# A change to a kernel

A Trainium2 kernel in raw Bass. Each change is traced through the code before it is run; then its result is given, and at the end why.

## The inputs

From the reference program:

~~~python
kernel_name = 'mk_seq_preln_d4_jaxref_r8_7c16f6'
~~~

The reference program's inputs, by name, type and shape:

~~~text
L0_attn_x: float32 [8, 512, 128]
L0_attn_W1: float32 [128, 384]
L0_attn_b1: float32 [384]
L0_attn_W2: float32 [128, 128]
L0_attn_b2: float32 [128]
L0_ffn_macro_w: float32 [128, 4]
L0_ffn_micro_w: float32 [4, 128, 2]
L0_ffn_gate_w: float32 [8, 128, 256]
L0_ffn_up_w: float32 [8, 128, 256]
L0_ffn_down_w: float32 [8, 256, 128]
L1_attn_w_qkv: float32 [128, 384]
L1_attn_b_qkv: float32 [384]
L1_attn_w_proj: float32 [128, 128]
L1_attn_b_proj: float32 [128]
L1_ffn_router_w: float32 [128, 8]
L1_ffn_w1: float32 [8, 128, 512]
L1_ffn_b1: float32 [8, 512]
L1_ffn_w2: float32 [8, 512, 128]
L1_ffn_b2: float32 [8, 128]
L2_attn_W_qkv: float32 [384, 128]
L2_attn_W_o: float32 [128, 128]
L2_ffn_w_gate: int32 [384, 128]
L2_ffn_w_up: int32 [384, 128]
L2_ffn_w_down: int32 [128, 384]
L3_attn_wq: float32 [128, 128]
L3_attn_w_down: float32 [128, 64]
L3_attn_wk_up: float32 [64, 128]
L3_attn_wv_up: float32 [64, 128]
L3_attn_wo: float32 [128, 128]
L3_ffn_gate_w: float32 [128, 8]
L3_ffn_w1: float32 [8, 128, 512]
L3_ffn_b1: float32 [8, 512]
L3_ffn_w2: float32 [8, 512, 128]
L3_ffn_b2: float32 [8, 128]
~~~

## The kernel

This version passes the check below. Parts that the changes do not touch are left out, as marked.

~~~python
from contextlib import ExitStack
import numpy as np
import concourse.bass as bass
from concourse import mybir
F32 = mybir.dt.float32
BF16 = mybir.dt.bfloat16
U16 = mybir.dt.uint16
I32 = mybir.dt.int32
U32 = mybir.dt.uint32
ALU = mybir.AluOpType
ACT = mybir.ActivationFunctionType
AX = mybir.AxisListType
# ... lines 13 to 20 left out
def _layout():
    at = 0
# ... lines 23 to 31 left out
    ]:
        COLS[name] = (at, n)
        at += n
    return at
# ... lines 36 to 40 left out
    def wait_ge(self, sem, value):
        if value > self.known.get(sem.name, 0):
            self.known[sem.name] = value
            self.eng.wait_ge(sem, value)
class Steps:
    def __init__(self, sem):
        self.sem, self.now = sem, 0
# ... lines 48 to 51 left out
def bc(ap, axis, shape):
    return ap.unsqueeze(axis).broadcast_to(shape)
def lanes(pieces, gap):
    order = {}
    for engine in ("PE", "DVE", "ACT", "POOL", "SP"):
        rows = [(at[engine] + gap * b, k, name, b) for k, (name, at) in enumerate(pieces) if engine in at for b in range(B)]
# ... lines 58 to 86 left out
    for engine, text in texts.items():
# ... lines 88 to 234 left out
UNITS = {"l0a_n": 1, "l0_q": 1, "l0_kv": 1, "l0_st": 1, "l0_sc0": 2, "l0_sc1": 2, "l0_o": 1, "l0_pj": 1,
         "g0_up": 2, "g3_up": 2, "m1_up": 2,
# ... lines 237 to 245 left out
FILL = (ORDER0["PE"] + ORDER1["PE"] + [("m1_up", e) for e in range(NEXP)]
        + ORDER2["PE"] + [("g3_up", s) for s in range(SLOTS[3])])
LN = ("l0a_n", "l0f_n", "l1a_n", "l1f_n", "l2a_n", "l2f_n", "l3a_n", "l3f_n")
XT_READ = {"l0a_n": ("l0_q", "l0_kv"), "l0f_n": ("l0t_r",), "l1a_n": ("l1_q", "l1_kv"), "l1f_n": ("l1t_r",), "l2a_n": ("l2_q", "l2_v"),
           "l2f_n": ("l2f_0", "l2f_1", "l2f_2"), "l3a_n": ("l3_q", "l3_lat"), "l3f_n": ("l3t_r",)}
LNSET = {"l0a_n": (0, 0), "l1a_n": (0, B), "l2a_n": (0, 2 * B), "l0f_n": (1, 0), "l1f_n": (1, B), "l2f_n": (1, 2 * B),
         "l3a_n": (2, 0), "l3f_n": (3, 0)}
TAIL0 = {"l0f_n": 0, "l1f_n": B, "l3f_n": 2 * B}
def ln_at(key):
    k, first = LNSET[key[0]]
    return k, first + key[1]
def tail_no(name, b):
    return TAIL0[name] + b
def count_units():
    out, at, uses = {}, {3: 0, 4: 0}, [0] * 4
# ... lines 261 to 269 stand in the diff
SEMS = (["bar", "cst_in", "later_in", "zero0", "zero1", "zero3", "w1_in", "f2_in", "b2_in", "rows_in", "out_done",
         "pe_step", "dve_step", "act_step", "pool_step", "hb_clear",
         "bias_done", "stk0", "stk1", "max_row0", "max_row1",
         "pv0", "pv1", "og_out0", "og_out1",
         "logits_on", "hot", "tsub", "texp", "slots", "scatter0", "scatter1", "y0_in", "y1_in", "mixed",
         "tab", "pattern", "g_half", "gx0", "gx1", "gx2", "gx3", "gw0", "gw1", "gw2", "gw3", "turned", "gT", "g_act", "g_down", "g_y", "g_tok",
         "y_out0", "y_out1", "y_out2", "y_out3", "rope", "tanh", "padded", "q1_neg", "k1_neg", "q1_exp", "k1_exp", "q1_in", "q1_on", "k1_on",
         "mx0", "mx1", "m_tok", "y1_rows", "m_turn", "mT", "m_down", "m_out0", "m_out1", "m_y"]
        + [f"{n}{k}" for n in ("stats", "rstd", "xn_done") for k in range(4)]
        + [f"{n}{k}" for n in ("hi", "rest", "mid", "low", "max_hi", "max_mid", "max_low") for k in range(2)]
        + [f"x_in{b}" for b in range(8)] + [f"filled{u}" for u in range(4)] + [f"drained{u}" for u in range(4)])
def build(nc, inp, out):
    with ExitStack() as ctx:
        def sb(name, shape, dt=F32):
            return ctx.enter_context(nc.sbuf_tensor(name, shape, dt))
        PE, V, A, G, S = nc.tensor, nc.vector, nc.scalar, nc.gpsimd, nc.sync
        sem = {n: ctx.enter_context(nc.semaphore(n)) for n in SEMS}
# ... lines 287 to 296 left out
        XT = sb("XT", [128, 2, 576])
# ... lines 298 to 306 left out
        MW = sb("MW", [128, 8192])
# ... lines 308 to 317 left out
        tc4 = sb("tc4", [128, 4, D])
        oT4 = sb("oT4", [128, 4, D])
        hb2 = sb("hb2", [128, 3, T])
        mx = [sb(f"mx{i}", [128, 2, 8, 4]) for i in range(2)]
        rden = sb("rden", [128, 4 * H])
        cb = sb("cb", [128, 864], BF16)
        rt = sb("rt", [128, 1024])
        xr = [sb(f"xr{i}", [128, 4, 132]) for i in range(3)]
        hota = sb("hota", [128, NT, 8])
        gate = sb("gate", [128, NT])
        sidu = sb("sidu", [128, NT], U32)
        gidu = sb("gidu", [128, NT], U32)
        run = sb("run", [128, 8])
        tab = sb("tab", [128, 3, 23])
# ... lines 332 to 337 stand in the diff
        ps = ctx.enter_context(nc.psum_tensor("ps", [128, 8, 512], F32))
        def w(name):
            o, n = COLS[name]
            return W[:, o:o + n]
        ident = w("ident")
        identb = cb[:, 0:128]
        def dram(name, shape):
            return nc.dram_tensor(name, shape, F32, kind="Internal").ap()
        xs = {0: dram("xs0", (4 * 4096 + TS, 132)), 1: dram("xs1", (8192, 132)), 3: dram("xs3", (8 * 4096 + TS, 132))}
        ys = {0: dram("ys0", (4097 + 8 * 128, 128)), 1: dram("ys1", (4097 + 8 * 128, 128)), 3: out}
        IDC, NOBODY = 128, 65536.0
        zf = hb2[:, :, :].rearrange("p j t -> p (j t)")
        def zero_pieces():
            rows = []
# ... lines 352 to 360 left out
        def unit(key, k=0):
            u, n = UNIT[key[0], key[1], k]
            return u, n, ps[:, 2 * u:2 * u + 2, :].rearrange("p a n -> p (a n)")
        def after(key, k=0):
# ... lines 365 to 402 left out
        kvms = [rt[:, 144 * k:144 * k + 144] for k in range(4)]
        vflat = [Vp[k][:, :, :, :].rearrange("p c h e -> p (c h e)") for k in range(2)]
        q1 = [qf[k][:, :] for k in range(2)] + [vflat[k][:, 0:512] for k in range(2)]
        k1 = ktok + [vflat[k][:, 512:1024].rearrange("p (t d) -> p t d", t=4) for k in range(2)]
        l1v = [spl[i][:, :, :].rearrange("p k t -> p (k t)").bitcast(F32)[:, 0:516].rearrange("p (t n) -> p t n", t=4) for i in range(2)]
        l1v += [vflat[k][:, 1024:1540].rearrange("p (t n) -> p t n", t=4) for k in range(2)]
        yg1 = hb2[:, 0, :].rearrange("p (t d) -> p t d", t=4)
        rdens = [rden[:, 16 * k:16 * k + 16] for k in range(4)]
        mw1 = MW[:, 0:4096].rearrange("p (e f) -> p e f", e=8)
        mw2 = MW[:, 4096:8192].rearrange("p (c d) -> p c d", c=32)
        f2o = COLS["l0_kv"][0]
        f2 = W[:, f2o:f2o + 1152]
        b2v = XT[:, :, :].rearrange("p a t -> p (a t)")[:, 0:1024]
# ... lines 416 to 421 stand in the diff
        P2 = [MW[:, 4096 + 2048 * k:6144 + 2048 * k] for k in range(2)]
        P3 = [MW[:, 2048 * k:2048 * k + 2048] for k in range(2)]
        opb = [[tmpA[:, 1024 * l + 512 * k:1024 * l + 512 * k + 512].rearrange("p (g q) -> p g q", g=4) for k in range(2)] for l in range(2)]
        tcs = [tco[:, 2 * l, :, :] for l in range(2)]
        ots = [tco[:, 2 * l + 1, :, :] for l in range(2)]
        eye64 = cb[:, 128:192]
        mM = cb[:, 192:480].rearrange("p (v k) -> p v k", v=3)
        mE = cb[:, 480:864].rearrange("p (v k) -> p v k", v=3)
        QORD, KORD = [0, 0, 0, 1, 1, 2], [0, 1, 2, 0, 1, 0]
        STACK = [224, 224]
        def col(h):
            return 1024 * (h // 8) + 512 * (h % 2), h % 8 // 2
        rope_t = rt[:, 0:512]
# ... lines 435 to 461 left out
        def pe_program(e):
            e = Seat(e)
            bars = 0
            def barrier():
                nonlocal bars
                bars += 1
                PE.drain().then_inc(sem["bar"], 1)
                e.wait_ge(sem["bar"], 5 * bars)
# ... lines 470 to 532 left out
            for name, b in ORDER0["PE"]:
# ... lines 534 to 561 left out
                elif name in ("l0_sc0", "l0_sc1"):
# ... lines 563 to 567 left out
                    for pp in range(2):
                        for c in range(2):
                            at = 128 * (2 * r + pp) + 64 * c
                            for g in range(4):
                                u, n, p = unit((name, b), g // 2)
                                o = 512 * (g % 2) + 256 * pp
                                m = PE.matmul(p[64 * c:64 * c + 64, o:o + 256], l0_kt[i][32 * g:32 * g + 32, at:at + 64],
                                              l0_qm[i][32 * g:32 * g + 32, :, at:at + 64], start=True, stop=True,
# ... lines 576 to 612 left out
            def g0_turn(s):
                e.wait_ge(gx[s % 4], 16 * (s // 4 + 1))
                e.wait_ge(sem["gT"], s)
                for v in range(2):
                    m = PE.transpose(ps[:, 6, 128 * v:128 * v + 128], xst0[s % 4][:, v, 0:128], ident)
# ... lines 618 to 631 left out
            def g0_down(s):
# ... lines 633 to 636 left out
                for v in range(2):
                    for j in range(4):
                        at = 256 * v + 128 * (j // 2)
                        m = PE.matmul(ps[:, 7, at:at + 128], h[:, j, 128 * v:128 * v + 128], wt_[:, 1024 + 128 * j:1152 + 128 * j],
# ... lines 641 to 691 left out
                        m = PE.matmul(p[:, 128 * t:128 * t + 128], oT4[:, t, :], w("l1_proj"), start=True, stop=True)
                    m.then_inc(filled[u], 1)
                elif name == "l1t_r":
                    route(1, b)
                elif name == "l1t_c":
                    count(1, b)
            barrier()
            def m_turn(x):
                e.wait_ge(mxs[x % 2], 16 * (x // 2 + 1))
                e.wait_ge(sem["mT"], x)
                for v in range(4):
                    m = PE.transpose(ps[:, 6, 128 * v:128 * v + 128], xst1[x % 2][:, v, 0:128], ident)
                m.then_inc(sem["m_turn"], 1)
# ... lines 705 to 716 stand in the diff
                    m_turn(x + 1)
                e.wait_ge(sem["mT"], x + 1)
                for k in range(2):
                    u, n, p = unit(("m1_up", x), k)
                    e.wait_ge(drained[u], n)
                    for jj in range(2):
                        j = 2 * k + jj
                        m = PE.matmul(p[:, 512 * jj:512 * jj + 512], mw1[:, x, 128 * j:128 * j + 128], xsT1[x % 2], start=True, stop=True)
                    m.then_inc(filled[u], 1)
                if x > 0:
                    m_down(x - 1)
            m_down(NEXP - 1)
            barrier()
            for name, b in ORDER2["PE"]:
# ... lines 731 to 748 left out
                elif name[:4] == "l2_m":
                    t = int(name[4])
                    for half in range(2):
                        u, n, p = unit((name, b), half)
                        e.wait_ge(drained[u], n)
                        for r in range(4):
                            v = 0 if t == 0 and r == 0 else (2 if t == 3 and r == 3 else 1)
                            for k in range(2):
                                PE.matmul(p[32 * r:32 * r + 32, 512 * k:512 * k + 384], eye64[64 * k:64 * k + 64, 0:32],
                                          bc(mM[64 * k:64 * k + 64, v, :], 1, [64, 4, 96]), start=True, stop=False,
                                          tile_position=(64 * k, 32 * r), skip_group_check=True)
                        e.wait_ge(stk[0], STACK[0] * (b + 1))
                        for s in range(4):
                            for r in range(4):
                                at = 128 * t + 32 * r
                                for k in range(2):
                                    m = PE.matmul(p[32 * r:32 * r + 32, 512 * k + 96 * s:512 * k + 96 * s + 96],
                                                  Q2[64 * k:64 * k + 64, 4 * half + s, at:at + 32], K2[64 * k:64 * k + 64, 4 * half + s, at:at + 96],
# ... lines 767 to 770 left out
                elif name[:4] == "l2_e":
                    t = int(name[4])
                    for half in range(2):
                        u, n, p = unit((name, b), half)
                        e.wait_ge(drained[u], n)
                        for c in range(2):
                            v = 0 if 2 * t + c == 0 else (2 if 2 * t + c == 7 else 1)
                            for k in range(2):
                                PE.matmul(p[:, 512 * k + 256 * c:512 * k + 256 * c + 256], mE[64 * k:64 * k + 64, v, :],
                                          bc(eye64[64 * k:64 * k + 64, :], 1, [64, 4, 64]), start=(c == 0), stop=False,
                                          tile_position=(64 * k, 0), skip_group_check=True)
                        e.wait_ge(max_row[0], 96 * (b + 1))
                        for c in range(2):
                            at = 128 * t + 64 * c
                            for s in range(4):
                                for k in range(2):
                                    o = 512 * k + 256 * c + 64 * s
                                    m = PE.matmul(p[:, o:o + 64], K2[64 * k:64 * k + 64, 4 * half + s, at:at + 128], Q2[64 * k:64 * k + 64, 4 * half + s, at:at + 64],
                                                  start=False, stop=True, tile_position=(64 * k, 0), skip_group_check=True)
                        m.then_inc(filled[u], 1)
                elif name[:4] == "l2_o":
# ... lines 792 to 797 left out
                    for c in range(2):
                        for h in range(H):
                            g, j = h // 4, h % 4
                            at = 128 * g + 64 * c
                            o = col(h)[0] + 256 * c + 64 * col(h)[1]
                            m = PE.matmul(ps[32 * j:32 * j + 16, 6, at:at + 64], Vp[0][:, 2 * t + c, h, :], P2[t % 2][:, o:o + 64],
# ... lines 804 to 871 left out
                elif name[:4] == "l3_b":
# ... lines 873 to 880 left out
                    for h in range(H):
                        g, j = h // 4, h % 4
                        m = PE.matmul(ps[32 * j:32 * j + 16, 7, 128 * g:128 * g + 128], Vp[1][:, 4 * i + kt, h, :],
# ... lines 884 to 891 left out
            def grouped3():
                wts, hts, xst, xsT, ysb = gviews(3)
                NS, s0 = SLOTS[3], SLOT0[3]
                def turn_x(s):
                    e.wait_ge(gx[s % 4], 16 * (RING0[3][s % 4] + s // 4 + 1))
                    e.wait_ge(sem["gT"], s0 + s)
                    for v in range(2):
                        m = PE.transpose(ps[:, 6, 128 * v:128 * v + 128], xst[s % 4][:, v, 0:128], ident)
                    m.then_inc(sem["turned"], 1)
                def down(s):
# ... lines 902 to 905 left out
                    for v in range(2):
                        for j in range(4):
                            m = PE.matmul(ps[:, 7, 256 * v:256 * v + 128], h[:, j, 128 * v:128 * v + 128], wt_[:, 512 + 128 * j:640 + 128 * j],
# ... lines 909 to 928 left out
        def dve_program(e):
# ... lines 930 to 932 left out
            def barrier():
                nonlocal bars
                bars += 1
                V.drain().then_inc(sem["bar"], 1)
                e.wait_ge(sem["bar"], 5 * bars)
# ... lines 938 to 982 left out
            def best(L, b):
# ... lines 984 to 993 left out
                own.end(V.tensor_tensor(out=t0, in0=src, in1=bc(top, 2, [128, 4, E]), op=ALU.is_equal))
                settled()
                own.end(V.tensor_tensor(out=t0, in0=t0, in1=bc(w("first")[:, 0:E], 1, [128, 4, E]), op=ALU.mult))
# ... lines 997 to 999 left out
                V.tensor_tensor(out=hot, in0=t0, in1=bc(r2, 2, [128, 4, E]), op=ALU.is_equal).then_inc(sem["hot"], 1)
            def weights(L, b):
# ... lines 1002 to 1009 left out
                if L == 0:
# ... lines 1011 to 1024 left out
                    own.end(V.tensor_tensor(out=d, in0=d, in1=bc(rs[:, 2, :], 2, [128, 4, 4]), op=ALU.mult))
# ... lines 1026 to 1032 left out
                else:
                    V.tensor_tensor(out=rb[:, 1, :, :], in0=lg[:, :, 0:8], in1=bc(rs[:, 0, :], 2, [128, 4, 8]),
# ... lines 1035 to 1065 left out
            def index(L, b):
# ... lines 1067 to 1074 left out
                if L == 1:
                    kp = rb[:, 6, :, :]
                    own.end(V.tensor_tensor(out=kp, in0=v, in1=bc(w("lim"), 1, [128, 4, 8]), op=ALU.is_lt))
# ... lines 1078 to 1118 left out
            def tables0():
                NS, NB = SLOTS[0], 4 * B
# ... lines 1121 to 1126 left out
                own.end(V.tensor_tensor(out=four(cnt), in0=runs0, in1=bc(w("run0"), 1, [128, B, 4]), op=ALU.subtract))
# ... lines 1128 to 1130 left out
                own.end(V.tensor_tensor(out=cmp, in0=bc(cnt, 2, [128, NB, 16]), in1=bc(w("kk"), 1, [128, NB, 16]), op=ALU.is_gt))
# ... lines 1132 to 1142 left out
                own.end(V.tensor_tensor(out=big, in0=bc(sl, 2, [128, NS, NB]), in1=bc(end, 1, [128, NS, NB]), op=ALU.is_ge))
# ... lines 1144 to 1146 left out
                own.end(V.scalar_tensor_tensor(out=four(val), in0=bc(w("eid")[:, 0:4], 1, [128, B, 4]), scalar=4096.0, in1=four(val),
# ... lines 1148 to 1151 left out
                own.end(V.tensor_tensor(out=big, in0=big, in1=bc(step, 1, [128, NS, NB]), op=ALU.mult))
                settled()
                at, es = tab[:, 0, 0:NS], tab[:, 1, 0:NS]
                own.end(V.tensor_reduce(out=at, in_=big, axis=AX.X, op=ALU.add))
                settled()
                own.end(V.scalar_tensor_tensor(out=at, in0=sl, scalar=float(TS), in1=at, op0=ALU.mult, op1=ALU.add))
                settled()
                own.end(V.tensor_scalar(out=at, in0=at, scalar1=val[:, 0:1], scalar2=4.0 * 4096, op0=ALU.add, op1=ALU.min))
                settled()
                own.end(V.tensor_copy(row_at[:, 0, 0:NS], at))
                own.end(V.tensor_scalar(out=at, in0=at, scalar1=1.0 / 4096, scalar2=None, op0=ALU.mult))
                settled()
                three = flat[:, 0:3 * NS].rearrange("p (s n) -> p s n", s=NS)
                own.end(V.tensor_tensor(out=three, in0=bc(at, 2, [128, NS, 3]), in1=bc(w("eid")[:, 1:4], 1, [128, NS, 3]), op=ALU.is_ge))
# ... lines 1166 to 1169 left out
            def tables3():
                E, NS = 8, 23
# ... lines 1172 to 1181 left out
                own.end(V.tensor_tensor(out=cmp, in0=bc(cnt, 2, [128, E, 16]), in1=bc(w("kk"), 1, [128, E, 16]), op=ALU.is_gt))
# ... lines 1183 to 1191 left out
                own.end(V.tensor_tensor(out=big, in0=bc(sl, 2, [128, NS, E]), in1=bc(end, 1, [128, NS, E]), op=ALU.is_ge))
# ... lines 1193 to 1197 left out
                own.end(V.tensor_tensor(out=big, in0=bc(es, 2, [128, NS, E]), in1=bc(w("eid")[:, 0:E], 1, [128, NS, E]), op=ALU.is_equal))
                settled()
                b2 = f(512, NS * E).rearrange("p (s e) -> p s e", s=NS)
                own.end(V.tensor_tensor(out=b2, in0=big, in1=bc(sta, 1, [128, NS, E]), op=ALU.mult))
# ... lines 1202 to 1212 left out
            own.end(V.memset(npow[:, :], -0.5))
            own.end(V.memset(XT[:, :, :], 0.0))
            settled()
            own.end(V.memset(ps[:, :, :], 0.0))
# ... lines 1217 to 1220 left out
            for name, b in ORDER0["DVE"]:
# ... lines 1222 to 1227 left out
                elif name == "l0_kv":
# ... lines 1229 to 1233 left out
                    V.tensor_tensor(out=ktok[i], in0=pv[:, :, 0:128], in1=bc(w("l0_bkv")[:, 0:128], 1, [128, 4, 128]), op=ALU.add)
                    for j in range(4):
                        m = V.tensor_tensor(out=vpad[i][:, :, :, j, 8 * j:8 * j + 8],
                                            in0=pv[:, :, 128:256].rearrange("p t (g j e) -> p t g j e", g=4, j=4)[:, :, :, j, :],
                                            in1=bc(w("l0_bkv")[:, 128:256].rearrange("p (g j e) -> p g j e", g=4, j=4)[:, :, j, :], 1, [128, 4, 4, 8]),
                                            op=ALU.add)
                    m.then_inc(drained[u], 1)
                elif name in ("l0_sc0", "l0_sc1"):
# ... lines 1242 to 1244 left out
                    for half in range(2):
                        u, n, p = unit((name, b), half)
                        e.wait_ge(filled[u], n + 1)
                        V.tensor_tensor(out=l0_P(i, r, half).rearrange("p (h q) -> p h q", h=16), in0=p.rearrange("p (h q) -> p h q", h=16),
                                        in1=bc(w("causal64"), 1, [128, 16, 64]), op=ALU.mult).then_inc(drained[u], 1)
# ... lines 1250 to 1271 left out
            def g0_down(s):
                y, x_ = ysb0[s % 4], xst0[s % 4]
                e.wait_ge(sem["g_half"], s + 1)
                for v in range(2):
                    m = V.scalar_tensor_tensor(out=y[:, v, :], in0=ps[:, 7, 256 * v + 128:256 * v + 256], scalar=x_[:, v, 130:131],
# ... lines 1277 to 1283 left out
            for name, b in ORDER1["DVE"]:
# ... lines 1285 to 1308 left out
                elif name == "l1_kv":
# ... lines 1310 to 1315 left out
                    V.tensor_tensor(out=k1[i], in0=pv[:, :, 0:128], in1=bc(w("l1_bkv")[:, 0:128], 1, [128, 4, 128]), op=ALU.add)
                    V.tensor_tensor(out=l1v[i][:, :, 0:128], in0=pv[:, :, 128:256], in1=bc(w("l1_bkv")[:, 128:256], 1, [128, 4, 128]),
# ... lines 1318 to 1321 left out
                elif name == "l1_st":
# ... lines 1323 to 1326 left out
                    V.tensor_tensor(out=kvms[i][:, 0:128].rearrange("p (h e) -> p h e", h=H), in0=p[:, 0:128].rearrange("p (h e) -> p h e", h=H),
                                    in1=bc(w("hmask_nat"), 2, [128, H, 8]), op=ALU.mult)
                    V.tensor_scalar(out=kvms[i][:, 128:144], in0=w("hmask_nat"), scalar1=p[:, 128:129], scalar2=None,
                                    op0=ALU.mult).then_inc(drained[u], 1)
                elif name == "l1_o":
# ... lines 1332 to 1341 left out
                    V.tensor_tensor(out=tc4[:, :, :].rearrange("p t (h e) -> p t h e", h=H), in0=pv[:, :, 0:128].rearrange("p t (h e) -> p t h e", h=H),
                                    in1=bc(rd, 3, [128, 4, H, 8]), op=ALU.mult).then_inc(drained[u], 1)
                elif name == "l1_pj":
                    x_at[b] = (sem["bias_done"], B + b + 1)
                    add_x4((name, b), b)
                elif name[:2] == "l1":
                    tail(1, name, b)
            barrier()
            def m_turn(x):
                if x > 1:
                    for k in range(2):
                        e.wait_ge(filled_of(("m1_up", x - 2), k), after(("m1_up", x - 2), k))
                e.wait_ge(sem["m_turn"], x + 1)
                V.tensor_copy(xsT1[x % 2], ps[:, 6, :]).then_inc(sem["mT"], 1)
                e.wait_ge(mxs[x % 2], 16 * (x // 2 + 1))
                V.tensor_tensor(out=tok1[x], in0=xst1[x % 2][:, :, IDC], in1=w("trow")[:, 4 * (x % 2):4 * (x % 2) + 4],
                                op=ALU.min).then_inc(sem["m_tok"], 1)
# ... lines 1359 to 1367 stand in the diff
                    m_turn(x + 1)
                if x > 0:
                    m_down(x - 1)
            m_down(NEXP - 1)
            barrier()
            for i in range(2):
                V.memset(XT[:, i, 0:32], 0.0).then_inc(sem["padded"], 1)
                V.memset(XT[:, i, 544:576], 0.0).then_inc(sem["padded"], 1)
                V.memset(Vp[i][:, :, :, 8:9], 1.0).then_inc(sem["padded"], 1)
            start_run("run3", 8)
            def rope(key, dst, scale):
                u, n, p = unit(key)
                no = 2 * key[1] + (1 if key[0] == "l3_k" else 0)
                e.wait_ge(low[1], 2 * key[1])
# ... lines 1382 to 1386 left out
            def out_t(key, l, t):
# ... lines 1388 to 1396 left out
                V.tensor_tensor(out=tcs[l][:, t, :].rearrange("p (h e) -> p h e", h=H), in0=pv[:, :, 0:8], in1=bc(rdens[k], 2, [128, H, 8]),
# ... lines 1398 to 1456 left out
            def grouped3():
                wts, hts, xst, xsT, ysb = gviews(3)
                NS, s0 = SLOTS[3], SLOT0[3]
                def turn_x(s):
# ... lines 1461 to 1464 left out
                    V.tensor_copy(xsT[s % 2], ps[:, 6, 0:256]).then_inc(sem["gT"], 1)
                def down(s):
# ... lines 1467 to 1472 left out
                    for v in range(2):
                        own.end(V.tensor_tensor(out=y[:, v, :], in0=ps[:, 7, 256 * v:256 * v + 128], in1=wt_[:, 1028:1156], op=ALU.add))
# ... lines 1475 to 1488 left out
        def act_program(e):
            e = Seat(e)
            bars = 0
            def barrier():
                nonlocal bars
                bars += 1
                A.drain().then_inc(sem["bar"], 1)
                e.wait_ge(sem["bar"], 5 * bars)
            def xt_copy(key):
# ... lines 1498 to 1504 left out
                A.copy(xt_cols(key), p[:, 0:512]).then_inc(drained[u], 1)
            def ln_norm(key):
# ... lines 1507 to 1511 left out
                for t in range(4):
                    m = A.activation(dst[:, t, 0:128], X[:, 4 * b + t, :], ACT.Identity, bias=rst[:, k, 2, t:t + 1], scale=rst[:, k, 1, t:t + 1])
                m.then_inc(xn_done[k], 1)
            def split1(key, l, ready, value):
# ... lines 1516 to 1520 left out
                for j in range(2):
                    A.copy(spls[l][j][:, 0, :], qks[l][j]).then_inc(hi[l], 1)
            def split2(key, l):
                b = key[1]
                for j in range(2):
                    e.wait_ge(rest[l], 2 * b + j + 1)
                    A.copy(spls[l][j][:, 1, :], qks[l][j]).then_inc(mid[l], 1)
            barrier()
            for name, b in ORDER0["ACT"]:
# ... lines 1530 to 1532 left out
                elif name == "l0_q":
# ... lines 1534 to 1537 left out
                    for j in range(4):
                        A.activation(l0_qm[i][:, j, :], p[:, 0:512], ACT.Identity, bias=w("l0_bqj")[:, j:j + 1], scale=w("jmask")[:, j:j + 1])
                    A.activation(qf[i][:, :], p[:, 0:512], ACT.Identity, bias=w("l0_bq"))
                    A.activation(l0_kt[i], p[:, 512:1024], ACT.Identity, bias=w("l0_bk")).then_inc(drained[u], 1)
                elif name == "l0_o":
# ... lines 1543 to 1546 left out
                    A.copy(l0_oT[i].rearrange("p (t c q) -> p c t q", t=4, c=2),
                           p.rearrange("p (c n) -> p c n", c=2)[:, :, 0:256].rearrange("p c (t q) -> p c t q", t=4)).then_inc(drained[u], 1)
                elif name == "l0t_r":
                    u, n, p = unit((name, b))
                    e.wait_ge(drained[u], n + 1)
                    A.activation(lgs[b % 2][:, :, :], lgs[b % 2][:, :, :], ACT.Sigmoid).then_inc(sem["logits_on"], 1)
            barrier()
            def g0_turn(s):
# ... lines 1555 to 1558 left out
                A.copy(xsT0[s % 2], ps[:, 6, 0:256]).then_inc(sem["gT"], 1)
            def g0_up(s):
                if s > 1:
                    e.wait_ge(sem["g_down"], s - 1)
                for k in range(2):
                    u, n, p = unit(("g0_up", s), k)
                    e.wait_ge(filled[u], n + 1)
                    A.activation(hts0[s % 2][:, 2 * k:2 * k + 2, :].rearrange("p j t -> p (j t)"), p[:, 0:512], ACT.Tanh,
                                 scale=0.5).then_inc(sem["g_act"], 1)
            def g0_down(s):
# ... lines 1569 to 1572 left out
                for v in range(2):
                    m = A.activation(y[:, v, :], ps[:, 7, 256 * v:256 * v + 128], ACT.Identity, scale=x_[:, v, 129:130])
                m.then_inc(sem["g_half"], 1)
            for name, b in ORDER1["ACT"]:
# ... lines 1577 to 1587 left out
                elif name == "l1_q":
# ... lines 1589 to 1592 left out
                    A.activation(q1[i], p[:, 0:512], ACT.Identity, bias=w("l1_bq")).then_inc(drained[u], 1)
                elif name in ("l1_qe", "l1_ke"):
# ... lines 1595 to 1598 left out
                    e.wait_ge(sem["q1_on" if j == 0 else "k1_on"], b)
                    A.activation(rr[j][:, :], src, ACT.Relu, scale=-1.0).then_inc(sem["q1_neg" if j == 0 else "k1_neg"], 1)
                    e.wait_ge(sem["q1_neg" if j == 0 else "k1_neg"], b + 1)
                    A.activation(rr[j][:, :], rr[j][:, :], ACT.Exp, scale=-1.0).then_inc(sem["q1_exp" if j == 0 else "k1_exp"], 1)
                elif name == "l1_tr":
                    u, n, p = unit((name, b))
                    if b > 0:
                        e.wait_ge(filled_of(("l1_pj", b - 1)), after(("l1_pj", b - 1)))
                    e.wait_ge(filled[u], n + 1)
                    A.copy(oT4[:, :, :].rearrange("p t d -> p (t d)"), p[:, 0:512]).then_inc(drained[u], 1)
                elif name == "l1t_w":
                    d = rbs[b % 2][:, 1, :, :]
                    e.wait_ge(sem["tsub"], b + 1)
                    A.activation(d, d, ACT.Exp).then_inc(sem["texp"], 1)
# ... lines 1613 to 1619 stand in the diff
                    for jj in range(2):
                        j = 2 * k + jj
                        m = A.activation(hts1[x % 2][:, j, :], p[:, 512 * jj:512 * jj + 512], ACT.Relu, bias=w("l1_b1")[:, 4 * x + j:4 * x + j + 1])
                    m.then_inc(drained[u], 1)
            barrier()
            for name, b in ORDER2["ACT"]:
                i = b % 2
                if name in LN:
                    xt_copy((name, b))
                elif name == "l2_q":
                    u, n, p = unit((name, b))
                    e.wait_ge(low[0], 2 * b)
                    e.wait_ge(filled[u], n + 1)
                    A.activation(qf[0][:, :], p[:, 0:512], ACT.Identity, scale=ATT_SCALE)
                    A.copy(kf[:, :], p[:, 512:1024]).then_inc(drained[u], 1)
# ... lines 1635 to 1640 left out
                elif name == "l2_v":
# ... lines 1642 to 1645 left out
                    for c in range(8):
                        m = A.copy(Vp[0][:, c, :, 0:8], p[:, 128 * c:128 * c + 128].rearrange("p (h e) -> p h e", h=H))
                    m.then_inc(drained[u], 1)
                elif name == "l3_v":
# ... lines 1650 to 1653 left out
                    for t in range(4):
                        m = A.copy(Vp[1][:, 4 * i + t, :, 0:8], p[:, 128 * t:128 * t + 128].rearrange("p (h e) -> p h e", h=H))
                    m.then_inc(drained[u], 1)
                elif name[:4] == "l2_e":
# ... lines 1658 to 1660 left out
                    for half in range(2):
                        u, n, p = unit((name, b), half)
                        e.wait_ge(filled[u], n + 1)
                        A.activation(P2[t % 2][:, 1024 * half:1024 * half + 1024], p, ACT.Exp).then_inc(drained[u], 1)
                elif name[:4] == "l3_e":
# ... lines 1666 to 1668 left out
                    for half in range(2):
                        u, n, p = unit((name, b), half)
                        e.wait_ge(filled[u], n + 1)
                        A.activation(P3[k % 2][:, 1024 * half:1024 * half + 1024], p, ACT.Exp).then_inc(drained[u], 1)
                elif name[:4] == "l2_o":
# ... lines 1674 to 1678 left out
                    A.copy(opb[0][t % 2].rearrange("p g q -> p (g q)"), ps[:, 6, :]).then_inc(og_out[0], 1)
                elif name[:4] == "l3_b" and BLK3[int(name[4])][0] == BLK3[int(name[4])][1]:
# ... lines 1681 to 1685 left out
                    A.copy(opb[1][t % 2].rearrange("p g q -> p (g q)"), ps[:, 7, :]).then_inc(og_out[1], 1)
                elif name in ("l2_u", "l3_u"):
# ... lines 1688 to 1693 left out
                    A.copy(ots[l][:, :, :].rearrange("p t d -> p (t d)"), p[:, 0:512]).then_inc(drained[u], 1)
                elif name in ("l2f_0", "l2f_1", "l2f_2"):
# ... lines 1696 to 1699 left out
                    if b:
                        e.wait_ge(filled_of(("l2f_o", b - 1)), after(("l2f_o", b - 1)))
                    e.wait_ge(filled[u], n + 1)
                    A.activation(hb2[:, j, :], p[:, 0:512], ACT.Tanh, scale=0.5).then_inc(sem["tanh"], 1)
                elif name == "l3_lat":
                    u, n, p = unit((name, b))
                    if b:
                        for reader in ("l3_k", "l3_v"):
                            e.wait_ge(filled_of((reader, b - 1)), after((reader, b - 1)))
                    e.wait_ge(filled[u], n + 1)
                    A.copy(lat, p[0:64, 0:512]).then_inc(drained[u], 1)
                elif name == "l3t_w":
                    d = rbs[0][:, 1, :, :]
# ... lines 1713 to 1718 stand in the diff
                NS, s0 = SLOTS[3], SLOT0[3]
                for s in range(NS):
                    if s > 1:
                        e.wait_ge(sem["g_down"], s0 + s - 1)
                    h, wt_ = hts[s % 2], wts[s % 4]
                    e.wait_ge(gw[s % 4], 16 * (RING0[3][s % 4] + s // 4 + 1))
                    for k in range(2):
                        u, n, p = unit(("g3_up", s), k)
                        e.wait_ge(filled[u], n + 1)
                        for jj in range(2):
                            j = 2 * k + jj
                            m = A.activation(h[:, j, :], p[:, 256 * jj:256 * jj + 256], ACT.Gelu, bias=wt_[:, 1024 + j:1025 + j])
                        m.then_inc(drained[u], 1)
            grouped3()
        def pool_program(e):
            e = Seat(e)
            own = Steps(sem["pool_step"])
            bars = 0
# ... lines 1737 to 1743 stand in the diff
                e.wait_ge(stats[k], no + 1)
                e.wait_ge(xn_done[k], no)
                own.end(G.tensor_scalar(out=rst[:, k, 0, :], in0=bmv[:, k, :, 1], scalar1=1e-5, scalar2=None, op0=ALU.add))
                e.wait_ge(own.sem, own.now)
                if key[0][:2] != "l1":
                    G.tensor_tensor(out=rst[:, k, 1, :], in0=rst[:, k, 0, :], in1=npow[:, :], op=ALU.pow).then_inc(rstd_on[k], 1)
                    return
                own.end(G.tensor_tensor(out=rst[:, k, 1, :], in0=rst[:, k, 0, :], in1=npow[:, :], op=ALU.pow))
                own.end(G.tensor_scalar(out=rst[:, k, 2, :], in0=bmv[:, k, :, 0], scalar1=-1.0, scalar2=None, op0=ALU.mult))
                e.wait_ge(own.sem, own.now)
                G.tensor_tensor(out=rst[:, k, 2, :], in0=rst[:, k, 2, :], in1=rst[:, k, 1, :], op=ALU.mult).then_inc(rstd_on[k], 1)
            def add_bias(key, name):
                b = key[1]
                k, no = ln_at(key)
                e.wait_ge(xn_done[k], no + 1)
                G.tensor_tensor(out=X[:, 4 * b:4 * b + 4, :], in0=X[:, 4 * b:4 * b + 4, :], in1=bc(w(name), 1, [128, 4, 128]),
                                op=ALU.add).then_inc(sem["bias_done"], 1)
            def split1(key, l, ready, value):
                b = key[1]
                e.wait_ge(ready, value)
                for j in range(2):
                    e.wait_ge(hi[l], 2 * b + j + 1)
                    G.tensor_tensor(out=qks[l][j], in0=qks[l][j], in1=spls[l][j][:, 0, :], op=ALU.subtract).then_inc(rest[l], 1)
            def split2(key, l):
                b = key[1]
                for j in range(2):
                    e.wait_ge(rest[l], 2 * b + j + 1)
                    e.wait_ge(mid[l], 2 * b + j + 1)
                    G.tensor_tensor(out=spls[l][j][:, 2, :], in0=qks[l][j], in1=spls[l][j][:, 1, :], op=ALU.subtract).then_inc(low[l], 1)
            def split_max(key, l):
# ... lines 1774 to 1782 left out
                G.tensor_copy(msp[l][:, 0, :], mv).then_inc(max_hi[l], 1)
                e.wait_ge(max_hi[l], 2 * no + 1)
                G.tensor_tensor(out=mv, in0=mv, in1=msp[l][:, 0, :], op=ALU.subtract).then_inc(max_hi[l], 1)
                e.wait_ge(max_hi[l], 2 * no + 2)
                G.tensor_copy(msp[l][:, 1, :], mv).then_inc(max_mid[l], 1)
                e.wait_ge(max_mid[l], no + 1)
                G.tensor_tensor(out=msp[l][:, 2, :], in0=mv, in1=msp[l][:, 1, :], op=ALU.subtract).then_inc(max_low[l], 1)
            def scatter(L, b):
# ... lines 1791 to 1795 left out
                for t in range(4):
                    G.indirect_dma_start(out=xs[L], out_offset=bass.IndirectOffsetOnAxis(ap=sidu[:, 4 * b + t:4 * b + t + 1], axis=0),
                                         in_=src[:, t, :], in_offset=None).then_inc(scat[n % 2], 16)
            own.end(G.memset(zf, 0.0))
            for i in range(2):
                G.memset(Vp[i][:, :, :, :], 0.0)
            e.wait_ge(own.sem, own.now)
            G.memset(zf[:, 0:1056].rearrange("p (r d) -> p r d", r=8)[:, :, IDC:IDC + 1], NOBODY).then_inc(sem["pattern"], 1)
# ... lines 1804 to 1814 left out
            def put(s, k, dst, y, how):
                e.wait_ge(sem["g_tok"], s + 1)
                for v in range(2):
                    at = bass.IndirectOffsetOnAxis(ap=toku[:, k, v:v + 1], axis=0)
                    G.indirect_dma_start(out=dst, out_offset=at, in_=y[:, v, :], in_offset=None, compute_op=how).then_inc(y_out[k], 16)
            for name, b in ORDER1["POOL"]:
                if name in ("l1a_s", "l1f_s"):
                    rstd((name, b))
                elif name == "g0_p":
                    put(b, b % 4, ys[0], ysb0[b % 4], ALU.bypass)
                elif name == "l1a_y":
                    add_bias(("l1a_n", b), "l1_bproj")
                elif name == "l1t_x":
                    scatter(1, b)
            for k in range(2):
                e.wait_ge(scat[k], 64 * B)
# ... lines 1831 to 1838 stand in the diff
                e.wait_ge(m_out[k], 64 * (NEXP // 2))
            barrier()
            for name, b in ORDER2["POOL"]:
                if name in ("l2a_s", "l2f_s", "l3a_s", "l3f_s"):
                    rstd((name, b))
                elif name in ("l2_n1", "l3_n1"):
                    split_max((name, b), int(name[1]) - 2)
                elif name == "l2_p1":
                    split1((name, b), 0, drained_of(("l2_q", b)), after(("l2_q", b)))
                elif name == "l3_p1":
                    split1((name, b), 1, sem["rope"], 2 * b + 2)
                elif name in ("l2_p2", "l3_p2"):
                    split2((name, b), int(name[1]) - 2)
                elif name in ("l3_q", "l3_k"):
                    dst = qks[1][0 if name == "l3_q" else 1]
                    e.wait_ge(drained_of((name, b)), after((name, b)))
                    G.tensor_tensor(out=dst, in0=dst, in1=rope_t, op=ALU.add).then_inc(sem["rope"], 1)
# ... lines 1856 to 1866 left out
        def sp_program(e):
            e = Seat(e)
            bars = 0
            def barrier():
                nonlocal bars
                bars += 1
                S.drain().then_inc(sem["bar"], 1)
                e.wait_ge(sem["bar"], 5 * bars)
            def stack(key, l):
# ... lines 1876 to 1878 left out
                for k in range(2):
                    S.dma_start(dst[0][64 * k + 6:64 * k + 23:8, :, :].rearrange("p s t -> p (s t)").bitcast(U16), inp["zeros"]).then_inc(stk[l], 16)
                for o in range(3):
                    for j in range(2):
                        at = 32 if l == 0 and j == 1 else 0
                        e.wait_ge(part[o], 2 * b + j + 1)
                        for blk in range(6):
                            if order[j][blk] == o:
                                S.dma_start(dst[j][blk:128:8, :, at:at + T], spls[l][j][:, o, :]).then_inc(stk[l], 16)
            def slot_row(i, s, top):
                return nc.values_load(row_at[0:1, i, s:s + 1], engines=[mybir.EngineType.SP], min_val=0, max_val=top,
                                      skip_runtime_bounds_check_because="made from counts of tokens: not negative, and held below the tables' ends")
            def fetch_w(L, s):
                k, E = s % 4, 4 if L == 0 else 8
                src = inp["l0_moe"] if L == 0 else inp["l3_moe"]
                S.dma_start(gviews(L)[0][k], src[bass.ds(slot_row(1, s, 128 * E - 128), 128), :]).then_inc(gw[k], 16)
            def fetch_x(L, s):
                k, E = s % 4, 4 if L == 0 else 8
                rows = xs[L][bass.ds(slot_row(0, s, E * 4096), TS), :].rearrange("(p u) d -> p u d", u=2)
                S.dma_start(gviews(L)[2][k], rows).then_inc(gx[k], 16)
            def grouped_ahead(L):
                if L == 0:
                    for b in (B - 2, B - 1):
                        e.wait_ge(filled_of(("l0_o", b)), after(("l0_o", b)))
                else:
# ... lines 1904 to 1916 stand in the diff
            for b in range(1, B):
                S.dma_start(X[:, 4 * b:4 * b + 4, :], inp["x"][:, 4 * b:4 * b + 4, :]).then_inc(sem[f"x_in{b}"], 16)
            S.dma_start(W[:, NW0:NW], inp["pack"][:, NW0:NW]).then_inc(sem["later_in"], 16)
            S.dma_start(cb[:, :].bitcast(U16), inp["cbf"]).then_inc(sem["later_in"], 16)
            e.wait_ge(sem["cst_in"], 16)
            barrier()
            e.wait_ge(sem["pattern"], 1)
            for name, b in ORDER0["SP"]:
                if name == "zero":
                    k, dst, src = zeros[b]
                    S.dma_start(dst, src).then_inc(zero_sem[k], 16)
            for first, n in ((0, 1), (4097, 512), (4609, 512)):
                S.dma_start(out[first:first + n, :].rearrange("(p r) d -> p (r d)", p=min(n, 128)), zf[0:min(n, 128), 0:128 * n // min(n, 128)]).then_inc(sem["out_done"], 16)
# ... lines 1930 to 1932 left out
            for r, n in ((0, 1536), (1536, 1536), (3072, 1024)):
                S.dma_start(ys[1][1 + r:1 + r + n, :].rearrange("(p r) d -> p (r d)", p=128), zf[:, 0:n]).then_inc(sem["y1_rows"], 16)
# ... lines 1935 to 1937 left out
            for name, b in ORDER1["SP"]:
                if name == "g0_f":
                    fetch(0, b)
                elif name == "f2":
                    S.dma_start(f2.bitcast(I32), inp["l2_ffn"]).then_inc(sem["f2_in"], 16)
                elif name == "l1_get":
                    due = min(2 * (b + 1) + 3, SLOTS[0])
                    for k in range(4):
                        e.wait_ge(y_out[k], 32 * len(range(k, due, 4)))
                    e.wait_ge(sem["mixed"], b)
                    S.dma_start(yg1, ys[0][1 + T * b:1 + T * b + T, :].rearrange("(t p) d -> p t d", p=128)).then_inc(sem["y0_in"], 16)
                elif name == "w1":
                    e.wait_ge(sem["g_down"], SLOTS[0])
                    S.dma_start(MW[:, 512 * b:512 * b + 512], inp["l1_moe"][:, 512 * b:512 * b + 512]).then_inc(sem["w1_in"], 16)
            e.wait_ge(sem["w1_in"], 256)
            barrier()
            def m_fetch(x):
                if x > 1:
# ... lines 1956 to 1964 stand in the diff
            for x in range(2, NEXP):
                m_fetch(x)
            e.wait_ge(sem["rows_in"], 192)
            barrier()
            for name, b in ORDER2["SP"]:
                if name == "l2_get":
                    e.wait_ge(sem["mixed"], B + b)
                    S.dma_start(xr[0][:, :, 0:128], ys[1][1 + T * b:1 + T * b + T, :].rearrange("(t p) d -> p t d", p=128)).then_inc(sem["y1_in"], 16)
                elif name == "l2_p2":
                    if b:
                        e.wait_ge(filled_of(("l2_e3", b - 1), 1), after(("l2_e3", b - 1), 1))
                    stack(("l2_p1", b), 0)
                elif name == "l3_p2":
# ... lines 1978 to 1981 left out
                elif name in ("l2_n2", "l3_n2"):
# ... lines 1983 to 1990 left out
                    for o in range(3):
                        for k in range(2):
                            S.dma_start(dst[64 * k + 8 * o + 6:64 * k + 8 * o + 7, :, :], mT[l][32 * k:32 * k + 32, o, :]).then_inc(max_row[l], 16)
# ... lines 1994 to 2052 left out
    both = lambda a, times: bits(np.tile(a.reshape(2, 1, 8, -1), (1, 2, 1, times)).reshape(2, 16, -1))
# ... lines 2054 to 2063 left out
def kernel(**inputs):
# ... lines 2065 to 2106 left out
    arrays["l1_b2"] = _spread(z["L1_ffn_b2"].reshape(1024))
# ... lines 2108 to 2121 left out
~~~

## The check

Each version is built for the chip and then run in the instruction-level simulator with its race detector on. The run must end, and the outputs must be finite and agree with the reference within bounds. A version can fail by a data race, a semaphore race, a deadlock, NaN or inf, wrong values, a read of memory that it has not written, or a refusal by the build. The simulator fills memory that was never written with NaN and refuses most reads of bytes that still belong to an earlier tile.

## Change 1, to the kernel above

~~~diff
--- before.py
+++ after.py
@@ -261,9 +261,9 @@
     for name, b in FILL:
         ring = 4 if name[:2] == "l0" else 3
         for k in range(UNITS.get(name, 0)):
-            u = at[ring] % ring
+            u = k if name == "m1_up" else at[ring] % ring
             out[name, b, k] = (u, uses[u])
-            at[ring] += 1
+            at[ring] += name != "m1_up"
             uses[u] += 1
     return out
 UNIT = count_units()
@@ -332,6 +332,7 @@
         toku = sb("toku", [128, 4, 2], U32)
         row_at = sb("row_at", [128, 2, 23], I32)
         npow = sb("npow", [128, 4])
+        mark = sb("mark", [128, 2])
         xp = [sb(f"xp{i}", [128, 4, 128]) for i in range(2)]
         spm = [sb(f"spm{i}", [128, 3, T], BF16) for i in range(2)]
         tl0 = sb("tl0", [128, 296])
@@ -416,6 +417,7 @@
         hts1 = [vflat[k].rearrange("p (j t) -> p j t", j=4) for k in range(2)]
         room1 = tco[:, :, :, :].rearrange("p a t d -> p (a t d)")
         xst1 = [room1[:, 528 * k:528 * k + 528].rearrange("p (u d) -> p u d", u=4) for k in range(2)]
+        m_half = [ps[:, bank, 0:256].rearrange("p (u d) -> p u d", u=2) for bank in (7, 4)]
         tok1 = [gidu[:, 4 * x:4 * x + 4] for x in range(NEXP)]
         xsT1 = [tmpA[:, 1024 + 512 * k:1536 + 512 * k] for k in range(2)]
         ysb1 = [qf[k][:, :].rearrange("p (u d) -> p u d", u=4) for k in range(2)]
@@ -705,12 +707,14 @@
             def m_down(x):
                 for k in range(2):
                     e.wait_ge(drained_of(("m1_up", x), k), after(("m1_up", x), k))
-                e.wait_ge(sem["m_y"], x)
                 for v in range(4):
+                    if v % 2 == 0 and x:
+                        e.wait_ge(sem["m_y"], 2 * (x - 1) + v // 2 + 1)
                     for j in range(4):
-                        m = PE.matmul(ps[:, 7, 128 * v:128 * v + 128], hts1[x % 2][:, j, 128 * v:128 * v + 128], mw2[:, 4 * x + j, :],
+                        m = PE.matmul(m_half[v // 2][:, v % 2, :], hts1[x % 2][:, j, 128 * v:128 * v + 128], mw2[:, 4 * x + j, :],
                                       start=(j == 0), stop=(j == 3), skip_group_check=True)
-                m.then_inc(sem["m_down"], 1)
+                    if v % 2 == 1:
+                        m.then_inc(sem["m_down"], 1)
             m_turn(0)
             for x in range(NEXP):
                 if x < NEXP - 1:
@@ -1359,9 +1363,10 @@
             def m_down(x):
                 e.wait_ge(sem["b2_in"], 16)
                 e.wait_ge(m_out[x % 2], 64 * (x // 2))
-                e.wait_ge(sem["m_down"], x + 1)
-                V.tensor_tensor(out=ysb1[x % 2], in0=ps[:, 7, :].rearrange("p (u d) -> p u d", u=4),
-                                in1=bc(b2v[:, 128 * x:128 * x + 128], 1, [128, 4, 128]), op=ALU.add).then_inc(sem["m_y"], 1)
+                for h in range(2):
+                    e.wait_ge(sem["m_down"], 2 * x + h + 1)
+                    V.tensor_tensor(out=ysb1[x % 2][:, 2 * h:2 * h + 2, :], in0=m_half[h], in1=bc(b2v[:, 128 * x:128 * x + 128], 1, [128, 2, 128]),
+                                    op=ALU.add).then_inc(sem["m_y"], 1)
             m_turn(0)
             for x in range(NEXP):
                 if x < NEXP - 1:
@@ -1613,7 +1618,7 @@
             barrier()
             for x in range(NEXP):
                 if x > 1:
-                    e.wait_ge(sem["m_down"], x - 1)
+                    e.wait_ge(sem["m_down"], 2 * (x - 1))
                 for k in range(2):
                     u, n, p = unit(("m1_up", x), k)
                     e.wait_ge(filled[u], n + 1)
@@ -1713,6 +1718,7 @@
                     e.wait_ge(sem["tsub"], B + b + 1)
                     A.activation(d, d, ACT.Exp).then_inc(sem["texp"], 1)
                     A.dma_start(out[1 + T * b:1 + T * b + T, :].rearrange("(t p) d -> p t d", p=128), X[:, 4 * b:4 * b + 4, :]).then_inc(sem["out_done"], 16)
+            A.activation(mark[:, 1:2], npow[:, 0:1], ACT.Gelu)
             barrier()
             def grouped3():
                 wts, hts, xst, xsT, ysb = gviews(3)
@@ -1737,7 +1743,7 @@
             def barrier():
                 nonlocal bars
                 bars += 1
-                G.drain().then_inc(sem["bar"], 1)
+                G.memset(mark[:, 0:1], 0.0).then_inc(sem["bar"], 1)
                 e.wait_ge(sem["bar"], 5 * bars)
             def rstd(key):
                 k, no = ln_at((key[0][:-1] + "n", key[1]))
@@ -1831,8 +1837,8 @@
             barrier()
             for x in range(NEXP):
                 e.wait_ge(sem["m_tok"], x + 1)
-                e.wait_ge(sem["m_y"], x + 1)
                 for v in range(4):
+                    e.wait_ge(sem["m_y"], 2 * x + v // 2 + 1)
                     G.indirect_dma_start(out=ys[1], out_offset=bass.IndirectOffsetOnAxis(ap=tok1[x][:, v:v + 1], axis=0),
                                          in_=ysb1[x % 2][:, v, :], in_offset=None).then_inc(m_out[x % 2], 16)
             for k in range(2):
@@ -1904,13 +1910,13 @@
                     e.wait_ge(pvd[0], 4 * B)
                     e.wait_ge(pvd[1], len(BLK3) * B)
                 e.wait_ge(sem["tab"], 1 if L == 0 else 2)
-                for s in range(4):
+                for s in range(2):
                     fetch_w(L, s)
             def fetch(L, s):
                 if s > 3:
                     e.wait_ge(sem["g_tok"], SLOT0[L] + s - 3)
                 fetch_x(L, s)
-                if s > 3:
+                if s > 1:
                     fetch_w(L, s)
             S.dma_start(X[:, 0:4, :], inp["x"][:, 0:4, :]).then_inc(sem["x_in0"], 16)
             S.dma_start(W[:, 0:NW0], inp["pack"][:, 0:NW0]).then_inc(sem["cst_in"], 16)
@@ -1956,9 +1962,9 @@
                     e.wait_ge(sem["m_turn"], x - 1)
                     e.wait_ge(sem["m_tok"], x - 1)
                 S.dma_start(xst1[x % 2], xs[1][512 * x:512 * x + 512, :].rearrange("(u p) d -> p u d", p=128)).then_inc(mxs[x % 2], 16)
-            S.dma_start(b2v, inp["l1_b2"]).then_inc(sem["b2_in"], 16)
             m_fetch(0)
             m_fetch(1)
+            S.dma_start(b2v, inp["l1_b2"]).then_inc(sem["b2_in"], 16)
             for n in range(2):
                 for tile, name in [(K2, "l2_krows"), (Q2, "l2_qrows")] + [(K3[i], "l3_krows") for i in range(2)] + [(Q3[i], "l3_qrows") for i in range(2)]:
                     S.dma_start(tile[6 + n:128:8, :, :].rearrange("p s t -> p (s t)").bitcast(U16), inp[name][n, :, :]).then_inc(sem["rows_in"], 16)
~~~

### Trace

1. The hunks, in order.
- `count_units`: `m1_up` takes unit `u = k` (banks 0-1, 2-3) and no longer advances `at[3]`; `uses[u]` still counts.
- New SBUF tensor `mark` [128, 2].
- `m_half`: columns 0:256 of PSUM banks 7 and 4, viewed [128, 2, 128].
- PE `m_down`: writes `m_half[v // 2]`, waits `m_y` per half, increments `m_down` twice per expert.
- DVE `m_down`: two adds, two `m_y` increments per expert.
- ACT: the `m_down` wait becomes `2 * (x - 1)`.
- ACT: a Gelu from `npow[:, 0:1]` into `mark[:, 1:2]` before the last barrier.
- Pool `barrier`: `G.drain()` becomes `G.memset(mark[:, 0:1], 0.0)` carrying the `bar` increment.
- Pool scatter: the `m_y` wait moves inside the `v` loop.
- SP: `grouped_ahead` fetches weights for 2 slots, `fetch` fetches weights when `s > 1`.
- SP: the `b2v` load moves behind `m_fetch(0)` and `m_fetch(1)`.

2. Unit counts. Do the waits on `filled[u]` and `drained[u]` still match? `n` is `uses[u]` at assignment, and every assignment increments it, so `n` remains the number of earlier fills of `u`. The PE waits `drained[u] >= n`, ACT waits `filled[u] >= n + 1`, and all seats read the same `UNIT` table. Later names start from a shifted `at[3]`, on units 0 to 2 as before, with counts from the same table. In the m1 phase, unit 0 for expert x+1 waits for ACT's drain of expert x. That drain needs `m_down >= 2(x-1)`, given by `m_down(x-2)`, which the PE issued in trip x-1. No cycle forms.

3. Bank 4. It belongs to unit 2 (`ps[:, 4:6, :]`). Can a unit user meet `m_half[1]`? Between the two barriers of the m1 phase only `m1_up` takes units, now 0 and 1; `m_turn` uses bank 6. DVE drains before incrementing `bar` on both sides, and so do PE and ACT, so earlier readers of unit 2 have finished and `ORDER2` starts after the last add. Bank 4 is free for the phase.

4. Accumulation. For v = 0 the group writes bank 7 columns 0:128 with `start=(j == 0)`; v = 1 writes columns 128:256 with its own start. The Trainium skill, "PSUM — Partial Sum Buffer", states that a first matmul clears the bits of the whole bank and leaves the data, and warns about two groups open at once. Group v = 0 is closed at j = 3 before v = 1 starts, so its sums stay. Bank 4 behaves the same for v = 2, 3. Each output is 128 fp32 columns inside one bank.

5. PE and DVE on the halves. `mw1` has `e=8`, so NEXP is 8.
- x = 0: no wait; `m_down` reaches 1 after v = 1 and 2 after v = 3. DVE waits 1, reads bank 7 while the PE writes bank 4: different banks.
- x = 1: v = 0 waits `m_y >= 1` (DVE's bank 7 read), v = 2 waits `m_y >= 2` (bank 4 read). DVE waits 3 and 4.
- x = 4: the PE waits 7 and 8; DVE waits 9 and 10.
- x = 7: the PE waits 13 and 14; DVE waits 15 and 16, the final total.
The increments ride on the last matmul of each half, and the Trainium skill, "TensorE: Matmul & The Clock Gate", states that matmuls end in program order. Each semaphore has one incrementing engine. The DVE add takes one PSUM input, all shapes [128, 2, 128], and token block v lands in `ysb1[:, v, :]` as before.

6. ACT overwrites `hts1[x % 2]`, last read by `m_down(x-2)`. Its completion brings `m_down` to 2(x-2)+2 = 2(x-1): 2 at x = 2, 12 at x = 7. The wait is exact.

7. Pool scatter. v = 0, 1 wait `2x + 1`, v = 2, 3 wait `2x + 2`, matching the halves of `ysb1`. DVE's rewrite still waits `m_out[x % 2] >= 64 * (x // 2)`, four DMAs of 16 per expert.

8. The Gelu. `npow` is written by `V.memset(npow[:, :], -0.5)` followed by `settled()`, several barriers earlier. Column 1 of `mark` has this single writer and no printed reader; Pool writes column 0, different bytes. ACT's drain follows. Nothing arises here.

9. The Pool barrier. Does `bar` still mean that Pool's earlier instructions are complete? The increment now fires when the memset completes. What did the drain cover?
- Pool DMAs: before the barriers after `ORDER1` and the m1 phase stand `scat[k] >= 64 * B` and `m_out[k] >= 64 * (NEXP // 2)`. `put` into `ys[0]` is tracked by `y_out`, which SP waits on in `l1_get`.
- Printed Pool compute in `rstd`, `add_bias`, `split1`, `split2`, `split_max` either ends in its own increment or is waited through `own`.
- The start block: `G.memset(Vp[i][:, :, :, :], 0.0)` carries no increment. The following `e.wait_ge(own.sem, own.now)` covers only `zf`'s memset, issued before it. Readers of `Vp` on other engines depend on a later Pool completion. Lines 1804 to 1814, which hold the position of the first barrier, are left out, as are the readers' waits.
Later Pool completions that would cover these memsets include `pattern` and the new memset. The Trainium skill, "GPSIMD Engine Reference", states that each core serves its own 16 partitions of every instruction in turn, that completion needs all eight cores with writes landed, and warns only of reads across cores between consecutive instructions. The new memset spans all 128 partitions, so all eight cores reach it after their share of the `Vp` memsets. The warning concerns a read by the next Pool instruction; here the consumers wait on `bar`. The repeated writes of `mark[:, 0:1]` are separated by the `bar` wait, which includes the previous memset's own increment. The count stays 5 per barrier. Whether the race detector credits this completion to earlier Pool writes, the Trainium skill does not say.

10. Weight fetches. `grouped_ahead` loads slots 0 and 1 into buffers 0 and 1; `fetch(L, 2)` and `fetch(L, 3)` load buffers 2 and 3; s = 4 onward is unchanged behind the `g_tok` wait. Every slot still gets one DMA on `gw[s % 4]`, so `16 * (RING0[3][s % 4] + s // 4 + 1)` holds. Slots 2 and 3 are issued later than before on SP, after the waits in `grouped_ahead`, provided that call precedes `fetch`, which `fetch_x` needs for `row_at` anyway. `fetch` for s = 2, 3 has no wait, so it cannot block on consumers. The call sites of `grouped_ahead` are left out.

11. The `b2v` load. `m_fetch(0)` and `m_fetch(1)` have no waits (`if x > 1`), so the load stays right after the barrier that ends the use of `XT`. DVE waits `b2_in >= 16` before reading.

12. Weighing. The counts on `m_down`, `m_y`, `gw` and the units agree, and no certain fault is shown. The riskiest new PSUM access is `m_half[1]` in bank 4, closed by `u = k if name == "m1_up"` and the wait `2 * (x - 1) + v // 2 + 1`. The remaining exposure is the Pool barrier of step 9, a possible race report on writes without increments. The forecast is a pass.

Verdict before the run: it passes the check (chance of passing: 66 in 100).

### Result

The version passed the check.

## Why change 1 passed

A near version failed with a data race:

~~~text
PsumBankConflict: PSUM bank conflict (core 0): DVE READ(ps) and the earlier PE WRITE(ps) both use PSUM bank 7, partitions 0-31, and nothing orders them: the earlier instruction is PE instruction #2312 and engine DVE is only synchronized with PE instructions through #2302.
Prior Instruction I-2736 :  PE Matmult out=[dt.float32@ps_set+3968:[[4096, 128], [1, 128]]] in=[dt.float32@MW_set+4224:[[8192, 128], [1, 128]], dt.float32@Vp0_set+896:[[2048, 128], [1, 128]]] start_tensor_calc=False stop_tensor_calc=False tile_size=(128, 128) tile_position=(0, 0) 
[cut]
~~~

From that version to this one (the hunks that bear on the fault; 2 others are left out):

~~~diff
--- before.py
+++ after.py
@@ -262,7 +262,7 @@
         ring = 4 if name[:2] == "l0" else 3
         for k in range(UNITS.get(name, 0)):
-            u = at[ring] % ring
+            u = k if name == "m1_up" else at[ring] % ring
             out[name, b, k] = (u, uses[u])
-            at[ring] += 1
+            at[ring] += name != "m1_up"
             uses[u] += 1
     return out
@@ -418,4 +418,5 @@
         room1 = tco[:, :, :, :].rearrange("p a t d -> p (a t d)")
         xst1 = [room1[:, 528 * k:528 * k + 528].rearrange("p (u d) -> p u d", u=4) for k in range(2)]
+        m_half = [ps[:, bank, 0:256].rearrange("p (u d) -> p u d", u=2) for bank in (7, 4)]
         tok1 = [gidu[:, 4 * x:4 * x + 4] for x in range(NEXP)]
         xsT1 = [tmpA[:, 1024 + 512 * k:1536 + 512 * k] for k in range(2)]
@@ -707,10 +708,12 @@
                 for k in range(2):
                     e.wait_ge(drained_of(("m1_up", x), k), after(("m1_up", x), k))
-                e.wait_ge(sem["m_y"], 4 * x)
                 for v in range(4):
+                    if v % 2 == 0 and x:
+                        e.wait_ge(sem["m_y"], 2 * (x - 1) + v // 2 + 1)
                     for j in range(4):
-                        m = PE.matmul(ps[:, 7, 128 * v:128 * v + 128], hts1[x % 2][:, j, 128 * v:128 * v + 128], mw2[:, 4 * x + j, :],
+                        m = PE.matmul(m_half[v // 2][:, v % 2, :], hts1[x % 2][:, j, 128 * v:128 * v + 128], mw2[:, 4 * x + j, :],
                                       start=(j == 0), stop=(j == 3), skip_group_check=True)
-                    m.then_inc(sem["m_down"], 1)
+                    if v % 2 == 1:
+                        m.then_inc(sem["m_down"], 1)
             m_turn(0)
             for x in range(NEXP):
@@ -1361,7 +1364,7 @@
                 e.wait_ge(sem["b2_in"], 16)
                 e.wait_ge(m_out[x % 2], 64 * (x // 2))
-                for v in range(4):
-                    e.wait_ge(sem["m_down"], 4 * x + v + 1)
-                    V.tensor_tensor(out=ysb1[x % 2][:, v, :], in0=ps[:, 7, 128 * v:128 * v + 128], in1=b2v[:, 128 * x:128 * x + 128],
+                for h in range(2):
+                    e.wait_ge(sem["m_down"], 2 * x + h + 1)
+                    V.tensor_tensor(out=ysb1[x % 2][:, 2 * h:2 * h + 2, :], in0=m_half[h], in1=bc(b2v[:, 128 * x:128 * x + 128], 1, [128, 2, 128]),
                                     op=ALU.add).then_inc(sem["m_y"], 1)
             m_turn(0)
~~~

The weak place was the overlap of DVE's add with the remaining matmuls of `m_down`. The deciding rule comes from the Trainium skill, "PSUM — Partial Sum Buffer": two engines on one bank and quadrant collide even at disjoint columns. The message agrees.

The near version kept all four blocks in bank 7 and incremented `m_down` after each `v`. Its write at `ps_set+3968` is 7 × 512 + 384, so v = 3. `MW_set+4224` is 4096 + 128, so x = 0, j = 1. That is matmul 13 counted from 0; #2302 lies ten earlier, at v = 0, j = 3. The unnamed read is therefore likely DVE's v = 0 add, released by `4 * x + v + 1` = 1.

The original kernel also used bank 7, protected by one `m_down` increment after all 16 matmuls.

Here `for bank in (7, 4)` separates the halves. `if v % 2 == 1` increments only after a bank's last matmul, and DVE waits `2 * x + h + 1`. The PE re-enters a bank only after `2 * (x - 1) + v // 2 + 1`. `u = k if name == "m1_up"` keeps `m1_up` off unit 2, which holds bank 4; no run shown puts a half in bank 4 without it.

The trace in hindsight. The forecast was right. Step 5 decided it: DVE reads bank 7 while the PE writes bank 4, and its counts (1, 2; 7, 8; 13, 14; 15, 16) recompute. Step 3 freed bank 4. Step 12 ranked bank 4's ownership first, while the near version failed on the bank 7 overlap of step 5.

Step 5 inferred NEXP = 8 from `e=8`. Steps 9 and 10 rested on left-out lines: the first barrier, the readers' waits, the `grouped_ahead` call sites. The result settles that the race detector reported nothing on the Pool memset barrier or the later weight fetches; it settles nothing about the chip.

To carry over. When a matmul-to-evacuation handoff is split into finer semaphore steps, check that each early read lies in a PSUM bank (or quadrant) that the PE has finished writing, since disjoint columns do not suffice. Check also that a newly borrowed bank has no other user in that phase.
